# Attention kernel: query/key projection split by operand into full-bank passes, probability transposes moved to one PSUM bank, and the input rounding moved to ScalarE with deeper prefetch

A Trainium2 kernel in raw Bass, reviewed for correctness before it was run.

## The reference

~~~python
import numpy as np
import jax
import jax.numpy as jnp
def _softmax(x, axis=-1):
    return jax.nn.softmax(x, axis=axis)
def _gelu(x):
    return jax.nn.gelu(x, approximate=True)
def _silu(x):
    return jax.nn.silu(x)
def _sigmoid(x):
    return jax.nn.sigmoid(x)
def _layernorm(x, axis=-1, eps=1e-05):
    m = jnp.mean(x, axis=axis, keepdims=True)
    v = jnp.var(x, axis=axis, keepdims=True)
    return (x - m) / jnp.sqrt(v + eps)
def _scatter_add(tgt, idx, src, axis=0):
    return tgt.at[idx].add(src)
def _segment_sum(src, seg, n):
    return jax.ops.segment_sum(src, seg, n)
kernel_name = 'mk_rec_standalone_d1_rec_r8_585824'
def setup_inputs(seed: int=0):
    np.random.seed(seed)
    _w = jnp.asarray
    def _rec_inputs():
        import jax
        import jax.numpy as jnp
        _rk = jax.random.key(seed)
        r_x = -0.000154596 + 0.999967 * jax.random.normal(jax.random.fold_in(_rk, 1), (2048, 64, 128), jnp.float32)
        return r_x
    r_x = _rec_inputs()
    def _L0_rec_setup():
        import jax, jax.numpy as jnp
        import numpy as np
        B, F, E = (2048, 64, 128)
        ATT_D, HEADS = (32, 4)
        def _split_heads(t):
            b, f, _ = t.shape
            return t.reshape(b, f, HEADS, ATT_D).transpose(2, 0, 1, 3)
        key = jax.random.key(seed)
        k0, k1, k2, k3, k4 = jax.random.split(key, 5)
        return {'x': jax.random.normal(k0, (B, F, E), dtype=jnp.float32), 'W_query': jax.random.normal(k1, (E, ATT_D * HEADS), dtype=jnp.float32) * 0.05, 'W_key': jax.random.normal(k2, (E, ATT_D * HEADS), dtype=jnp.float32) * 0.05, 'W_value': jax.random.normal(k3, (E, ATT_D * HEADS), dtype=jnp.float32) * 0.05, 'W_res': jax.random.normal(k4, (E, ATT_D * HEADS), dtype=jnp.float32) * 0.05}
    _L0_rec_all = _L0_rec_setup()
    _L0_rec_in = {k: v for k, v in _L0_rec_all.items() if k in ('W_query', 'W_key', 'W_value', 'W_res')}
    del _L0_rec_all
    return {'r_x': r_x, 'L0_rec_W_query': _L0_rec_in['W_query'], 'L0_rec_W_key': _L0_rec_in['W_key'], 'L0_rec_W_value': _L0_rec_in['W_value'], 'L0_rec_W_res': _L0_rec_in['W_res']}
def reference(r_x, L0_rec_W_query, L0_rec_W_key, L0_rec_W_value, L0_rec_W_res):
    import jax
    import jax.numpy as jnp
    def _L0_rec_ref(x, W_query, W_key, W_value, W_res):
        import jax, jax.numpy as jnp
        import numpy as np
        B, F, E = (2048, 64, 128)
        ATT_D, HEADS = (32, 4)
        def _split_heads(t):
            b, f, _ = t.shape
            return t.reshape(b, f, HEADS, ATT_D).transpose(2, 0, 1, 3)
        q = _split_heads(jnp.einsum('bfe,ed->bfd', x, W_query))
        k = _split_heads(jnp.einsum('bfe,ed->bfd', x, W_key))
        v = _split_heads(jnp.einsum('bfe,ed->bfd', x, W_value))
        scores = jnp.einsum('hbqd,hbkd->hbqk', q, k)
        attn = jax.nn.softmax(scores, axis=-1)
        out = jnp.einsum('hbqk,hbkd->hbqd', attn, v)
        out = out.transpose(1, 2, 0, 3).reshape(x.shape[0], x.shape[1], HEADS * ATT_D)
        out = out + jnp.einsum('bfe,ed->bfd', x, W_res)
        return jax.nn.relu(out)
    y = _L0_rec_ref(r_x, L0_rec_W_query, L0_rec_W_key, L0_rec_W_value, L0_rec_W_res)
    return y
_drawn_inputs = setup_inputs
def setup_inputs(seed=0):
    import zlib
    import numpy as np
    out = dict(_drawn_inputs(seed))
    spreads = {}
    factors = {}
    for name, (base, spread) in spreads.items():
        noise = np.random.default_rng([zlib.crc32(name.encode()), seed]).standard_normal(out[name].shape)
        drawn = base * np.exp(spread * noise) if base else spread * noise
        out[name] = jnp.asarray(drawn.astype(out[name].dtype))
    for name, factor in factors.items():
        out[name] = (out[name] * factor).astype(out[name].dtype)
    return out
~~~

## The kernel before

This version passed the check below.

~~~python
from contextlib import ExitStack
import concourse.bass as bass
from concourse import mybir
F32 = mybir.dt.float32
F32R = mybir.dt.float32r
ALU = mybir.AluOpType
ACT = mybir.ActivationFunctionType
AX_X = mybir.AxisListType.X
P = 128
HEADS = 4
D = 32
F = 64
BLK = 32
PAIRS = 2
SEQS = 2
TILES = 4
HALF = 2
BANK = 512
TOK = TILES * P
HTOK = HALF * P
VW = D + 1
OW = D + 2
O_AT = TILES * F
RING = 4
def attention_program(nc, x, w_query, w_key, w_value, w_res, out):
    B, _, E = x.shape
    COLS = HEADS * D
    assert E == P and COLS == P and x.shape[1] == F and F * SEQS == P
    N = B // (SEQS * TILES)
    assert N * SEQS * TILES == B and N % RING == 0 and N > 2 * RING
    x_blocks = x.rearrange("(n u s) (g t) (b i) -> n b t (u s g) i", u=TILES, s=SEQS, t=BLK, i=BLK)
    out_bodies = out.rearrange("(n u s) f e -> n (s f) u e", u=TILES, s=SEQS)
    with ExitStack() as ctx:
        def sb(name, shape, dt=F32):
            return ctx.enter_context(nc.sbuf_tensor(name, shape, dt))
        def banks(name, n=1):
            return ctx.enter_context(nc.psum_tensor(name, [P, n * BANK], F32))
        def sem(name):
            return ctx.enter_context(nc.semaphore(name))
        ident = sb("ident", [P, P])
        w_raw = sb("w_raw", [P, 4, COLS])
        w_hi = sb("w_hi", [P, 4, COLS], F32R)
        w_lo = sb("w_lo", [P, 4, COLS], F32R)
        x_in = sb("x_in", [P, 2, TOK])
        x_t = sb("x_t", [P, TOK])
        x_hi = [sb(f"x_hi{n}", [P, TOK], F32R) for n in range(RING)]
        x_lo = [sb(f"x_lo{n}", [P, TOK], F32R) for n in range(RING)]
        y = sb("y", [P, 2, TILES, COLS])
        qk = sb("qk", [P, 2, 2, HTOK])
        vr = [sb(f"vr{n}", [P, 2, 4, HALF, PAIRS, VW]) for n in range(RING)]
        v_rows = [sb(f"v_rows{n}", [P, 2, HALF, PAIRS, VW]) for n in range(2)]
        row_max = sb("row_max", [P, HEADS * TILES])
        shifted = sb("shifted", [P, TILES, HEADS, F])
        probs = sb("probs", [P, TILES, HEADS, F])
        probs_t = sb("probs_t", [P, 2, HALF * PAIRS, P])
        inv_sum = sb("inv_sum", [P, HEADS, TILES])
        attn = sb("attn", [P, 2, TILES, HEADS, D])
        ps_so = banks("ps_so", HEADS)
        ps_qk, ps_vr, ps_pt = banks("ps_qk"), banks("ps_vr"), banks("ps_pt", 2)
        w_loaded = sem("w_loaded")
        x_loaded = [sem(f"x_loaded{n}") for n in range(2)]
        y_stored = [sem(f"y_stored{n}") for n in range(2)]
        ident_zero, ident_ready = sem("ident_zero"), sem("ident_ready")
        ones_ready = sem("ones_ready")
        whi_ready, wlo_ready = sem("whi_ready"), sem("wlo_ready")
        xt_done, xhi_ready, xlo_ready = sem("xt_done"), sem("xhi_ready"), sem("xlo_ready")
        s_done, max_ready, shifted_ready, probs_ready = sem("s_done"), sem("max_ready"), sem("shifted_ready"), sem("probs_ready")
        v_moved = sem("v_moved")
        o_done, inv_ready, attn_ready, y_ready = sem("o_done"), sem("inv_ready"), sem("attn_ready"), sem("y_ready")
        qk_done, qk_ready = sem("qk_done"), sem("qk_ready")
        vr_done, vr_ready = sem("vr_done"), sem("vr_ready")
        pt_done, pt_ready, sum_ready = sem("pt_done"), sem("pt_ready"), sem("sum_ready")
        block = ctx.enter_context(nc.Block())
        def run(step):
            for i in range(N + 2):
                step(i, i % RING)
        def run_looped(engine, step):
            for i in range(RING):
                step(i, i)
            with engine.Fori(1, N // RING - 1) as ring:
                for n in range(RING):
                    step(ring * RING + n, n)
            for i in range(N - RING, N + 2):
                step(i, i % RING)
        def has(i):
            return not isinstance(i, int) or 0 <= i < N
        def halves(i, a):
            return i * 2 + a + 1
        def dma_count(i, n, each):
            return (i - n % 2) * (8 * each) + 16 * each
        @block.sync
        def _(sp):
            def load(i, n):
                for b in range(E // BLK):
                    sp.dma_start(x_in[b * BLK:(b + 1) * BLK, n % 2].rearrange("t (c i) -> t c i", i=BLK),
                                 x_blocks[i, b]).then_inc(x_loaded[n % 2], 16)
            def step(i, n):
                if has(i + 4):
                    sp.wait_ge(xt_done, i + 3)
                    load(i + 4, n)
                if has(i - 2):
                    sp.wait_ge(y_ready, i - 1)
                    sp.dma_start(out_bodies[i - 2], y[:, n % 2]).then_inc(y_stored[n % 2], 16)
            for i in range(4):
                if i >= 2:
                    sp.wait_ge(xt_done, i - 1)
                load(i, i)
            run(step)
            for n in range(2):
                sp.wait_ge(y_stored[n], 8 * N)
        @block.gpsimd
        def _(pool):
            def step(i, n):
                if has(i - 2):
                    pool.wait_ge(attn_ready, i - 1)
                    if has(i - 4):
                        pool.wait_ge(y_stored[n % 2], dma_count(i - 4, n, 1))
                    for a in range(2):
                        nc.gpsimd.tensor_tensor(
                            y[:, n % 2, a * HALF:(a + 1) * HALF].rearrange("k t (p j d) -> k j (t p) d", j=2, d=D),
                            attn[:, n % 2, a * HALF:(a + 1) * HALF].rearrange("k t (p j) d -> k j (t p) d", j=2),
                            vr[(n + 2) % RING][:, a, 2:4, :, :, 0:D].rearrange("k j t p d -> k j (t p) d"),
                            ALU.add).then_inc(sum_ready, 1)
                    pool.wait_ge(sum_ready, halves(i - 2, 1))
                    nc.gpsimd.tensor_scalar(y[:, n % 2], y[:, n % 2], 0.0, None, ALU.max).then_inc(y_ready, 1)
                if has(i):
                    pool.wait_ge(vr_ready, halves(i, 1))
                    if has(i - 2):
                        pool.wait_ge(o_done, i - 1)
                    if has(i - 2):
                        pool.wait_ge(y_ready, i - 1)
                    for j in range(2):
                        other = slice((1 - j) * F, (2 - j) * F)
                        nc.gpsimd.tensor_copy(
                            v_rows[n % 2][j * F:(j + 1) * F].rearrange("k a t p d -> k a (t p d)"),
                            vr[n][other, :, j].rearrange("k a t p d -> k a (t p d)")).then_inc(v_moved, 1)
                        pool.wait_ge(v_moved, i * 2 + j + 1)
            nc.gpsimd.memset(ident[:, :], 0.0).then_inc(ident_zero, 1)
            for n in range(RING):
                last = nc.gpsimd.memset(vr[n][:, :, :, :, :, :], 1.0)
            last.then_inc(ones_ready, 1)
            pool.wait_ge(ident_zero, 1)
            nc.gpsimd.affine_select(out=ident[:, :], in_=ident[:, :], compare_op=ALU.not_equal, fill=1.0, base=0,
                                    pattern=[[-1, P]], channel_multiplier=1).then_inc(ident_ready, 1)
            run(step)
        @block.tensor
        def _(pe):
            def project_qk(i, n, a):
                pe.wait_ge(xlo_ready, i + 1)
                if a == 1 or has(i - 1):
                    pe.wait_ge(qk_ready, halves(i, a) - 1)
                tok = slice(a * HTOK, (a + 1) * HTOK)
                for w in range(2):
                    ps = ps_qk[:, w * HTOK:(w + 1) * HTOK]
                    nc.tensor.matmul(ps, w_hi[:, w, :], x_hi[n][:, tok], start=True, stop=False)
                    nc.tensor.matmul(ps, w_lo[:, w, :], x_hi[n][:, tok], start=False, stop=False)
                    last = nc.tensor.matmul(ps, w_hi[:, w, :], x_lo[n][:, tok], start=False, stop=True)
                last.then_inc(qk_done, 1)
            def project_vr(i, n, a, tiles=range(HALF)):
                if tiles[0] == 0 and (a == 1 or has(i - 1)):
                    pe.wait_ge(vr_ready, halves(i, a) - 1)
                w_vr_hi = w_hi[:, 2:4, :].rearrange("p w c -> p (w c)")
                w_vr_lo = w_lo[:, 2:4, :].rearrange("p w c -> p (w c)")
                for t in tiles:
                    ps = ps_vr[:, t * 2 * COLS:(t + 1) * 2 * COLS]
                    tok = slice((a * HALF + t) * P, (a * HALF + t + 1) * P)
                    nc.tensor.matmul(ps, x_hi[n][:, tok], w_vr_hi, start=True, stop=False)
                    nc.tensor.matmul(ps, x_hi[n][:, tok], w_vr_lo, start=False, stop=False)
                    last = nc.tensor.matmul(ps, x_lo[n][:, tok], w_vr_hi, start=False, stop=True)
                if t == HALF - 1:
                    last.then_inc(vr_done, 1)
            def score(i):
                for u in range(TILES):
                    for s in range(SEQS):
                        for h in range(HEADS):
                            a, b = u // HALF, u % HALF * SEQS + s
                            rows, at = slice(h * D, (h + 1) * D), h * BANK + u * F
                            last = nc.tensor.matmul(
                                ps_so[s * F:(s + 1) * F, at:at + F], qk[rows, a, 0, b * F:(b + 1) * F],
                                qk[rows, a, 1, b * F:(b + 1) * F], start=True, stop=True)
                last.then_inc(s_done, 1)
            def transpose_probs(i, a):
                if has(i - 1):
                    pe.wait_ge(pt_ready, halves(i - 1, a))
                for t in range(HALF):
                    for p in range(PAIRS):
                        c, pair = t * PAIRS + p, probs[:, a * HALF + t, p * 2:p * 2 + 2, :].rearrange("q j f -> q (j f)")
                        last = nc.tensor.transpose(ps_pt[:, a * BANK + c * P:a * BANK + (c + 1) * P], pair, ident[:, :])
                last.then_inc(pt_done, 1)
            def weigh_values(i, n, a):
                for t in range(HALF):
                    for p in range(PAIRS):
                        for j in range(2):
                            for s in range(SEQS):
                                rows = slice(j * F, (j + 1) * F)
                                at = (p * 2 + j) * BANK + O_AT + (a * HALF + t) * OW
                                v = vr[n][rows, a, j, t, p, :] if s == j else v_rows[n % 2][rows, a, t, p, :]
                                last = nc.tensor.matmul(
                                    ps_so[s * F:(s + 1) * F, at:at + VW],
                                    probs_t[rows, a, t * PAIRS + p, s * F:(s + 1) * F],
                                    v, start=True, stop=True)
                return last
            def step(i, n):
                if has(i - 2):
                    weigh_values(i - 2, (n + 2) % RING, 0)
                    weigh_values(i - 2, (n + 2) % RING, 1).then_inc(o_done, 1)
                if has(i):
                    pe.wait_ge(qk_ready, halves(i, 1))
                    score(i)
                if has(i - 1):
                    pe.wait_ge(probs_ready, i)
                    transpose_probs(i - 1, 0)
                    transpose_probs(i - 1, 1)
                if has(i + 1):
                    project_qk(i + 1, (n + 1) % RING, 0)
                if has(i):
                    project_vr(i, n, 0)
                if has(i + 1):
                    project_qk(i + 1, (n + 1) % RING, 1)
                if has(i):
                    project_vr(i, n, 1, range(0, 1))
                if has(i):
                    pe.wait_ge(shifted_ready, i + 1)
                if has(i - 2):
                    pe.wait_ge(attn_ready, i - 1)
                if has(i - 1):
                    pe.wait_ge(pt_ready, halves(i - 1, 1))
                    pe.wait_ge(v_moved, (i - 1) * 2 + 2)
                if has(i):
                    project_vr(i, n, 1, range(1, HALF))
            pe.wait_ge(ident_ready, 1)
            pe.wait_ge(wlo_ready, 1)
            project_qk(0, 0, 0)
            project_qk(0, 0, 1)
            run_looped(pe, step)
        @block.scalar
        def _(act):
            def copy_qk(i, a):
                act.wait_ge(qk_done, halves(i, a))
                if has(i - 1):
                    act.wait_ge(s_done, i)
                nc.scalar.copy(qk[:, a].rearrange("p w t -> p (w t)"), ps_qk[:, :]).then_inc(qk_ready, 1)
            def copy_vr(i, n, a):
                act.wait_ge(vr_done, halves(i, a))
                if has(i - 4):
                    act.wait_ge(v_moved, i * 2 - 6)
                    act.wait_ge(o_done, i - 3)
                    act.wait_ge(sum_ready, halves(i - 4, a))
                nc.scalar.copy(
                    vr[n][:, a, :, :, :, 0:D],
                    ps_vr[:, :].rearrange("k (t j p d) -> k j t p d", t=HALF, j=4, p=PAIRS)).then_inc(vr_ready, 1)
            def copy_pt(i, a):
                act.wait_ge(pt_done, halves(i, a))
                if has(i - 1):
                    act.wait_ge(o_done, i)
                nc.scalar.copy(probs_t[:, a].rearrange("p c q -> p (c q)"), ps_pt[:, a * BANK:(a + 1) * BANK]).then_inc(pt_ready, 1)
            def step(i, n):
                if has(i - 1):
                    copy_pt(i - 1, 0)
                    copy_pt(i - 1, 1)
                if has(i + 1):
                    copy_qk(i + 1, 0)
                if has(i):
                    copy_vr(i, n, 0)
                if has(i + 1):
                    copy_qk(i + 1, 1)
                if has(i):
                    act.wait_ge(shifted_ready, i + 1)
                    if has(i - 1):
                        act.wait_ge(pt_done, halves(i - 1, 1))
                    nc.scalar.activation(probs[:, :].rearrange("q u h f -> q (u h f)"),
                                         shifted[:, :].rearrange("q u h f -> q (u h f)"),
                                         ACT.Exp).then_inc(probs_ready, 1)
                    copy_vr(i, n, 1)
            for w, weight in enumerate((w_query, w_key)):
                act.dma_start(w_raw[:, w, :], weight).then_inc(w_loaded, 16)
            for w, weight in ((2, w_value), (3, w_res)):
                for j in range(2):
                    act.dma_start(w_raw[:, w, j * F:(j + 1) * F].rearrange("e (p d) -> e p d", p=PAIRS),
                                  weight.rearrange("e (p j d) -> e j p d", p=PAIRS, j=2)[:, j]).then_inc(w_loaded, 16)
            act.wait_ge(w_loaded, 96)
            nc.scalar.copy(w_hi[:, :, :], w_raw[:, :, :]).then_inc(whi_ready, 1)
            act.wait_ge(ones_ready, 1)
            copy_qk(0, 0)
            copy_qk(0, 1)
            run(step)
        @block.vector
        def _(dve):
            def split_x(i, n):
                dve.wait_ge(x_loaded[n % 2], dma_count(i, n, 4))
                if has(i - 1):
                    dve.wait_ge(xlo_ready, i)
                nc.vector.transpose(x_t[:, :], x_in[:, n % 2]).then_inc(xt_done, 1)
                dve.wait_ge(xt_done, i + 1)
                if has(i - 4):
                    dve.wait_ge(vr_done, halves(i - 4, 1))
                nc.vector.tensor_copy(x_hi[n][:, :], x_t[:, :]).then_inc(xhi_ready, 1)
                dve.wait_ge(xhi_ready, i + 1)
                nc.vector.tensor_tensor(x_lo[n][:, :], x_t[:, :], x_hi[n][:, :].bitcast(F32),
                                        ALU.subtract).then_inc(xlo_ready, 1)
            def step(i, n):
                bank = ps_so[:, :].rearrange("q (h c) -> q h c", h=HEADS)
                scores = bank[:, :, 0:O_AT].rearrange("q h (u f) -> q h u f", f=F)
                heads = bank[:, :, O_AT:O_AT + TILES * OW].rearrange("q h (u d) -> q h u d", d=OW)
                if has(i):
                    dve.wait_ge(s_done, i + 1)
                    nc.vector.reduce_max(row_max[:, :].rearrange("q (h u) -> q h u", h=HEADS), scores,
                                         AX_X).then_inc(max_ready, 1)
                    dve.wait_ge(max_ready, i + 1)
                    if has(i - 1):
                        dve.wait_ge(probs_ready, i)
                    nc.vector.tensor_tensor(shifted[:, :].rearrange("q u h f -> q h u f"), scores,
                                            row_max[:, :].rearrange("q (h u) -> q h u", h=HEADS).unsqueeze(3)
                                            .to_broadcast([P, HEADS, TILES, F]),
                                            ALU.subtract).then_inc(shifted_ready, 1)
                if has(i - 2):
                    dve.wait_ge(o_done, i - 1)
                    nc.vector.reciprocal(inv_sum[:, :, :], heads[:, :, :, D]).then_inc(inv_ready, 1)
                    dve.wait_ge(inv_ready, i - 1)
                    if has(i - 4):
                        dve.wait_ge(sum_ready, halves(i - 4, 1))
                    nc.vector.tensor_tensor(
                        attn[:, n % 2].rearrange("q u h d -> q h u d"), heads[:, :, :, 0:D],
                        inv_sum[:, :, :].unsqueeze(3).to_broadcast([P, HEADS, TILES, D]),
                        ALU.mult).then_inc(attn_ready, 1)
                if has(i + 2):
                    split_x(i + 2, (n + 2) % RING)
            dve.wait_ge(whi_ready, 1)
            nc.vector.tensor_tensor(w_lo[:, :, :], w_raw[:, :, :], w_hi[:, :, :].bitcast(F32),
                                    ALU.subtract).then_inc(wlo_ready, 1)
            split_x(0, 0)
            split_x(1, 1)
            run(step)
_INS = ["r_x", "L0_rec_W_query", "L0_rec_W_key", "L0_rec_W_value", "L0_rec_W_res"]
def kernel(**inputs):
    import numpy as _np
    import concourse.bacc as _bacc
    from concourse import mybir as _mybir
    from concourse.bass_utils import run_bass_kernel_spmd as _run
    nc = _bacc.Bacc("TRN2", target_bir_lowering=False, num_devices=1)
    arrays, args = {}, []
    for name in _INS:
        a = _np.ascontiguousarray(inputs[name])
        arrays[f"in_{name}_dram"] = a
        args.append(nc.dram_tensor(f"in_{name}_dram", a.shape, _mybir.dt.from_np(a.dtype), kind="ExternalInput").ap())
    shape = inputs["r_x"].shape
    out = nc.dram_tensor("out_0_dram", shape, _mybir.dt.float32, kind="ExternalOutput").ap()
    attention_program(nc, *args, out)
    r = _run(nc, [arrays], core_ids=[0])
    return r.results[0]["out_0_dram"]
~~~

## The change

The change rebalances the engines of a software-pipelined attention kernel. Queries and keys are each projected for all 512 tokens into their own PSUM bank, with separate done/ready semaphores, so three wide matmuls per operand replace six half-width ones. The bank this needs is freed by letting both halves of the probability transposes take turns in a single bank, with a value projection placed between them. The rounding of x to float32r moves from VectorE to ScalarE. A double-buffered `x_t` and one more step of lookahead let the x transpose run ahead of the subtraction that makes `x_lo`.

~~~diff
--- before.py
+++ after.py
@@ -41,13 +41,13 @@
         w_raw = sb("w_raw", [P, 4, COLS])
         w_hi = sb("w_hi", [P, 4, COLS], F32R)
         w_lo = sb("w_lo", [P, 4, COLS], F32R)
         x_in = sb("x_in", [P, 2, TOK])
-        x_t = sb("x_t", [P, TOK])
+        x_t = [sb(f"x_t{n}", [P, TOK]) for n in range(2)]
         x_hi = [sb(f"x_hi{n}", [P, TOK], F32R) for n in range(RING)]
         x_lo = [sb(f"x_lo{n}", [P, TOK], F32R) for n in range(RING)]
         y = sb("y", [P, 2, TILES, COLS])
-        qk = sb("qk", [P, 2, 2, HTOK])
+        qk = sb("qk", [P, 2, TOK])
         vr = [sb(f"vr{n}", [P, 2, 4, HALF, PAIRS, VW]) for n in range(RING)]
         v_rows = [sb(f"v_rows{n}", [P, 2, HALF, PAIRS, VW]) for n in range(2)]
         row_max = sb("row_max", [P, HEADS * TILES])
         shifted = sb("shifted", [P, TILES, HEADS, F])
@@ -55,9 +55,9 @@
         probs_t = sb("probs_t", [P, 2, HALF * PAIRS, P])
         inv_sum = sb("inv_sum", [P, HEADS, TILES])
         attn = sb("attn", [P, 2, TILES, HEADS, D])
         ps_so = banks("ps_so", HEADS)
-        ps_qk, ps_vr, ps_pt = banks("ps_qk"), banks("ps_vr"), banks("ps_pt", 2)
+        ps_qk, ps_vr, ps_pt = banks("ps_qk", 2), banks("ps_vr"), banks("ps_pt")
         w_loaded = sem("w_loaded")
         x_loaded = [sem(f"x_loaded{n}") for n in range(2)]
         y_stored = [sem(f"y_stored{n}") for n in range(2)]
         ident_zero, ident_ready = sem("ident_zero"), sem("ident_ready")
@@ -66,9 +66,9 @@
         xt_done, xhi_ready, xlo_ready = sem("xt_done"), sem("xhi_ready"), sem("xlo_ready")
         s_done, max_ready, shifted_ready, probs_ready = sem("s_done"), sem("max_ready"), sem("shifted_ready"), sem("probs_ready")
         v_moved = sem("v_moved")
         o_done, inv_ready, attn_ready, y_ready = sem("o_done"), sem("inv_ready"), sem("attn_ready"), sem("y_ready")
-        qk_done, qk_ready = sem("qk_done"), sem("qk_ready")
+        q_done, q_ready, k_done, k_ready = sem("q_done"), sem("q_ready"), sem("k_done"), sem("k_ready")
         vr_done, vr_ready = sem("vr_done"), sem("vr_ready")
         pt_done, pt_ready, sum_ready = sem("pt_done"), sem("pt_ready"), sem("sum_ready")
         block = ctx.enter_context(nc.Block())
         def run(step):
@@ -94,15 +94,15 @@
                 for b in range(E // BLK):
                     sp.dma_start(x_in[b * BLK:(b + 1) * BLK, n % 2].rearrange("t (c i) -> t c i", i=BLK),
                                  x_blocks[i, b]).then_inc(x_loaded[n % 2], 16)
             def step(i, n):
-                if has(i + 4):
-                    sp.wait_ge(xt_done, i + 3)
-                    load(i + 4, n)
+                if has(i + 5):
+                    sp.wait_ge(xt_done, i + 4)
+                    load(i + 5, n + 1)
                 if has(i - 2):
                     sp.wait_ge(y_ready, i - 1)
                     sp.dma_start(out_bodies[i - 2], y[:, n % 2]).then_inc(y_stored[n % 2], 16)
-            for i in range(4):
+            for i in range(5):
                 if i >= 2:
                     sp.wait_ge(xt_done, i - 1)
                 load(i, i)
             run(step)
@@ -144,19 +144,19 @@
                                     pattern=[[-1, P]], channel_multiplier=1).then_inc(ident_ready, 1)
             run(step)
         @block.tensor
         def _(pe):
-            def project_qk(i, n, a):
+            def project(i, n, w, copied, done):
+                if has(i - 1):
+                    pe.wait_ge(copied, i)
+                ps = ps_qk[:, w * BANK:(w + 1) * BANK]
+                nc.tensor.matmul(ps, w_hi[:, w, :], x_hi[n][:, :], start=True, stop=False)
+                nc.tensor.matmul(ps, w_lo[:, w, :], x_hi[n][:, :], start=False, stop=False)
+                nc.tensor.matmul(ps, w_hi[:, w, :], x_lo[n][:, :], start=False, stop=True).then_inc(done, 1)
+            def project_qk(i, n):
                 pe.wait_ge(xlo_ready, i + 1)
-                if a == 1 or has(i - 1):
-                    pe.wait_ge(qk_ready, halves(i, a) - 1)
-                tok = slice(a * HTOK, (a + 1) * HTOK)
-                for w in range(2):
-                    ps = ps_qk[:, w * HTOK:(w + 1) * HTOK]
-                    nc.tensor.matmul(ps, w_hi[:, w, :], x_hi[n][:, tok], start=True, stop=False)
-                    nc.tensor.matmul(ps, w_lo[:, w, :], x_hi[n][:, tok], start=False, stop=False)
-                    last = nc.tensor.matmul(ps, w_hi[:, w, :], x_lo[n][:, tok], start=False, stop=True)
-                last.then_inc(qk_done, 1)
+                project(i, n, 0, q_ready, q_done)
+                project(i, n, 1, k_ready, k_done)
             def project_vr(i, n, a, tiles=range(HALF)):
                 if tiles[0] == 0 and (a == 1 or has(i - 1)):
                     pe.wait_ge(vr_ready, halves(i, a) - 1)
                 w_vr_hi = w_hi[:, 2:4, :].rearrange("p w c -> p (w c)")
@@ -172,21 +172,20 @@
             def score(i):
                 for u in range(TILES):
                     for s in range(SEQS):
                         for h in range(HEADS):
-                            a, b = u // HALF, u % HALF * SEQS + s
+                            tok = slice(u * P + s * F, u * P + (s + 1) * F)
                             rows, at = slice(h * D, (h + 1) * D), h * BANK + u * F
                             last = nc.tensor.matmul(
-                                ps_so[s * F:(s + 1) * F, at:at + F], qk[rows, a, 0, b * F:(b + 1) * F],
-                                qk[rows, a, 1, b * F:(b + 1) * F], start=True, stop=True)
+                                ps_so[s * F:(s + 1) * F, at:at + F], qk[rows, 0, tok], qk[rows, 1, tok], start=True, stop=True)
                 last.then_inc(s_done, 1)
             def transpose_probs(i, a):
-                if has(i - 1):
-                    pe.wait_ge(pt_ready, halves(i - 1, a))
+                if a == 1 or has(i - 1):
+                    pe.wait_ge(pt_ready, halves(i, a) - 1)
                 for t in range(HALF):
                     for p in range(PAIRS):
                         c, pair = t * PAIRS + p, probs[:, a * HALF + t, p * 2:p * 2 + 2, :].rearrange("q j f -> q (j f)")
-                        last = nc.tensor.transpose(ps_pt[:, a * BANK + c * P:a * BANK + (c + 1) * P], pair, ident[:, :])
+                        last = nc.tensor.transpose(ps_pt[:, c * P:(c + 1) * P], pair, ident[:, :])
                 last.then_inc(pt_done, 1)
             def weigh_values(i, n, a):
                 for t in range(HALF):
                     for p in range(PAIRS):
@@ -204,20 +203,19 @@
                 if has(i - 2):
                     weigh_values(i - 2, (n + 2) % RING, 0)
                     weigh_values(i - 2, (n + 2) % RING, 1).then_inc(o_done, 1)
                 if has(i):
-                    pe.wait_ge(qk_ready, halves(i, 1))
+                    pe.wait_ge(k_ready, i + 1)
                     score(i)
                 if has(i - 1):
                     pe.wait_ge(probs_ready, i)
                     transpose_probs(i - 1, 0)
+                if has(i):
+                    project_vr(i, n, 0)
+                if has(i - 1):
                     transpose_probs(i - 1, 1)
                 if has(i + 1):
-                    project_qk(i + 1, (n + 1) % RING, 0)
-                if has(i):
-                    project_vr(i, n, 0)
-                if has(i + 1):
-                    project_qk(i + 1, (n + 1) % RING, 1)
+                    project_qk(i + 1, (n + 1) % RING)
                 if has(i):
                     project_vr(i, n, 1, range(0, 1))
                 if has(i):
                     pe.wait_ge(shifted_ready, i + 1)
@@ -229,18 +227,22 @@
                 if has(i):
                     project_vr(i, n, 1, range(1, HALF))
             pe.wait_ge(ident_ready, 1)
             pe.wait_ge(wlo_ready, 1)
-            project_qk(0, 0, 0)
-            project_qk(0, 0, 1)
+            project_qk(0, 0)
             run_looped(pe, step)
         @block.scalar
         def _(act):
-            def copy_qk(i, a):
-                act.wait_ge(qk_done, halves(i, a))
-                if has(i - 1):
+            def copy_qk(i, w, done, ready):
+                act.wait_ge(done, i + 1)
+                if w == 0 and has(i - 1):
                     act.wait_ge(s_done, i)
-                nc.scalar.copy(qk[:, a].rearrange("p w t -> p (w t)"), ps_qk[:, :]).then_inc(qk_ready, 1)
+                nc.scalar.copy(qk[:, w, :], ps_qk[:, w * BANK:(w + 1) * BANK]).then_inc(ready, 1)
+            def round_x(i, n):
+                act.wait_ge(xt_done, i + 1)
+                if has(i - 4):
+                    act.wait_ge(vr_done, halves(i - 4, 1))
+                nc.scalar.copy(x_hi[n][:, :], x_t[n % 2][:, :]).then_inc(xhi_ready, 1)
             def copy_vr(i, n, a):
                 act.wait_ge(vr_done, halves(i, a))
                 if has(i - 4):
                     act.wait_ge(v_moved, i * 2 - 6)
@@ -252,19 +254,21 @@
             def copy_pt(i, a):
                 act.wait_ge(pt_done, halves(i, a))
                 if has(i - 1):
                     act.wait_ge(o_done, i)
-                nc.scalar.copy(probs_t[:, a].rearrange("p c q -> p (c q)"), ps_pt[:, a * BANK:(a + 1) * BANK]).then_inc(pt_ready, 1)
-            def step(i, n):
+                nc.scalar.copy(probs_t[:, a].rearrange("p c q -> p (c q)"), ps_pt[:, :]).then_inc(pt_ready, 1)
+            def step(i, n):
+                if has(i + 2):
+                    round_x(i + 2, (n + 2) % RING)
                 if has(i - 1):
                     copy_pt(i - 1, 0)
+                if has(i):
+                    copy_vr(i, n, 0)
+                if has(i - 1):
                     copy_pt(i - 1, 1)
                 if has(i + 1):
-                    copy_qk(i + 1, 0)
-                if has(i):
-                    copy_vr(i, n, 0)
-                if has(i + 1):
-                    copy_qk(i + 1, 1)
+                    copy_qk(i + 1, 0, q_done, q_ready)
+                    copy_qk(i + 1, 1, k_done, k_ready)
                 if has(i):
                     act.wait_ge(shifted_ready, i + 1)
                     if has(i - 1):
                         act.wait_ge(pt_done, halves(i - 1, 1))
@@ -280,24 +284,23 @@
                                   weight.rearrange("e (p j d) -> e j p d", p=PAIRS, j=2)[:, j]).then_inc(w_loaded, 16)
             act.wait_ge(w_loaded, 96)
             nc.scalar.copy(w_hi[:, :, :], w_raw[:, :, :]).then_inc(whi_ready, 1)
             act.wait_ge(ones_ready, 1)
-            copy_qk(0, 0)
-            copy_qk(0, 1)
+            round_x(0, 0)
+            round_x(1, 1)
+            copy_qk(0, 0, q_done, q_ready)
+            copy_qk(0, 1, k_done, k_ready)
             run(step)
         @block.vector
         def _(dve):
-            def split_x(i, n):
+            def transpose_x(i, n):
                 dve.wait_ge(x_loaded[n % 2], dma_count(i, n, 4))
-                if has(i - 1):
-                    dve.wait_ge(xlo_ready, i)
-                nc.vector.transpose(x_t[:, :], x_in[:, n % 2]).then_inc(xt_done, 1)
-                dve.wait_ge(xt_done, i + 1)
-                if has(i - 4):
-                    dve.wait_ge(vr_done, halves(i - 4, 1))
-                nc.vector.tensor_copy(x_hi[n][:, :], x_t[:, :]).then_inc(xhi_ready, 1)
+                if has(i - 2):
+                    dve.wait_ge(xlo_ready, i - 1)
+                nc.vector.transpose(x_t[n % 2][:, :], x_in[:, n % 2]).then_inc(xt_done, 1)
+            def rest_of_x(i, n):
                 dve.wait_ge(xhi_ready, i + 1)
-                nc.vector.tensor_tensor(x_lo[n][:, :], x_t[:, :], x_hi[n][:, :].bitcast(F32),
+                nc.vector.tensor_tensor(x_lo[n][:, :], x_t[n % 2][:, :], x_hi[n][:, :].bitcast(F32),
                                         ALU.subtract).then_inc(xlo_ready, 1)
             def step(i, n):
                 bank = ps_so[:, :].rearrange("q (h c) -> q h c", h=HEADS)
                 scores = bank[:, :, 0:O_AT].rearrange("q h (u f) -> q h u f", f=F)
@@ -323,14 +326,19 @@
                         attn[:, n % 2].rearrange("q u h d -> q h u d"), heads[:, :, :, 0:D],
                         inv_sum[:, :, :].unsqueeze(3).to_broadcast([P, HEADS, TILES, D]),
                         ALU.mult).then_inc(attn_ready, 1)
                 if has(i + 2):
-                    split_x(i + 2, (n + 2) % RING)
+                    rest_of_x(i + 2, (n + 2) % RING)
+                if has(i + 3):
+                    transpose_x(i + 3, n + 3)
             dve.wait_ge(whi_ready, 1)
             nc.vector.tensor_tensor(w_lo[:, :, :], w_raw[:, :, :], w_hi[:, :, :].bitcast(F32),
                                     ALU.subtract).then_inc(wlo_ready, 1)
-            split_x(0, 0)
-            split_x(1, 1)
+            transpose_x(0, 0)
+            transpose_x(1, 1)
+            rest_of_x(0, 0)
+            rest_of_x(1, 1)
+            transpose_x(2, 2)
             run(step)
 _INS = ["r_x", "L0_rec_W_query", "L0_rec_W_key", "L0_rec_W_value", "L0_rec_W_res"]
 def kernel(**inputs):
     import numpy as _np
~~~

## The check

The check is the build for the chip, then a run in the instruction-level simulator with its race detector on. The run must end, and the outputs must be finite and agree with the reference within bounds. The ways it can end:

A. it passes
B. a data race: two accesses to the same memory (SBUF, PSUM or DRAM) that nothing orders, a PSUM bank conflict among them
C. a semaphore race: a wait that different increments can meet, or an increment or clear that is not ordered with a wait and can change what the wait sees
D. deadlock or hang: instructions wait on each other for ever, whether the build finds the cycle, the simulator stops, or the run times out
E. NaN or inf turns up in an output or on the way
F. wrong values: finite, but they differ from the reference by more than the check allows
G. a read of memory that was never written or still holds another tile's data, or an access out of bounds
H. the build refuses the kernel: no space, an operand or instruction that the hardware rules do not allow, or a check of the builder such as low-precision accumulation
I. the chip stops the program with an error

## The review, before the run

N = 2048 / 8 = 256. All shared sequences below were followed at i = 0, 1, a middle i, and i = N-1 to N+1.

**PSUM space.** `ps_so` 4, `ps_qk` 2, `ps_vr` 1 and `ps_pt` 1 make exactly 8 banks. Each projection writes 512 fp32 columns, one full bank, which the Trainium skill's PSUM page gives as the limit of a matmul output.

**`qk` and its single wait (least trusted).** `score(i)` reads both `qk[rows, 0, tok]` and `qk[rows, 1, tok]`, but PE waits only on `k_ready, i + 1`. The latest `q_ready` wait before it, in `project_qk(i)`, covers only copy i-1.
- Safety rests on ScalarE finishing the q copy before the k copy, which it issues right after. The PSUM page calls the ScalarE queue strict FIFO, with updates firing on completion.
- The passing version already leaned on the same rule. Four `vr` memsets on GpSimd signal only through `last.then_inc(ones_ready, 1)`, and PE's final `last.then_inc` calls cover many matmuls.
- Overwrite: the q copy waits `s_done, i`, and the k copy sits behind it on ScalarE.

**`ps_qk`.** `project` waits `copied, i`, so the copy of step i-1 has left that bank. The copy waits `done, i + 1`. Q and K use different banks, so copying q while k is projected does not collide.

**`ps_pt`, now one bank.** The transposes of (i, a) wait `halves(i, a) - 1`. That is 2i for a=0, after `copy_pt(i-1, 1)`, and 2i+1 for a=1, after `copy_pt(i, 0)`. Each copy waits 2i+a+1 on `pt_done`. Writes and reads alternate strictly.

**Deadlock.** PE now runs transpose 0, value projection 0, transpose 1, then q/k. ScalarE runs copy_pt 0, copy_vr 0, copy_pt 1, then q, k. The orders match.
- `round_x(i+2)` heads ScalarE step i and needs `xt_done` i+3, incremented at the end of VectorE step i-1. That step needs `round_x(i+1)`, from ScalarE step i-1.
- Its `vr_done` requirement, 2i-2, comes from PE step i-2. No cycle appears.
- Prologue: transposes 0 and 1, rounds 0 and 1, subtractions 0 and 1, then transpose 2. `load(4)` waits `xt_done` 3, which transpose 2 supplies.

**`x_in`.** `load(i+5, n+1)` uses slot (i+5)%2, last read by transpose i+3, and waits `xt_done, i + 4`. `dma_count(3, 3, 4)` = 128 = two loads of four DMAs at 16. A load is issued only after the previous load on that semaphore was fully counted.

**`x_t`.** Transpose i waits `xlo_ready, i - 1`, so `rest_of_x(i-2)` is done. That subtraction itself waited for `round_x(i-2)`, so both readers are finished.

**`x_hi`, `x_lo` ring of four.** `round_x` waits `vr_done, halves(i - 4, 1)`, which follows PE's last read of trip i-4. `rest_of_x` no longer waits on it directly but inherits it through `xhi_ready`. PE inherits ScalarE's write through `xlo_ready`. The earlier version relied on such chains too: PE's last `vr` reads are ordered through `v_moved`.

**Counts at the ends.** Loads 0–4 plus 5–255, transposes 0–2 plus 3–255, rounds and subtractions 0–1 plus 2–255, projections 0 plus 1–255. All give 256. PE's dynamic loop covers i = 4..251, where every neighbouring trip exists, so `has` returning True is right.

**Layouts.** Tokens are ordered u·128 + s·64 + f, and `slice(u * P + s * F, ...)` selects exactly that. `n % 2` and `n + 3` preserve slot parity.

**Dtypes and numerics.** ScalarE writing a float32r tile already occurs for `w_hi`. The residual is taken from the rounded tile, so the three-product scheme is unchanged. The scores remain fp32.

**Unchanged and rechecked.** `ps_so` is protected by `shifted_ready` and `attn_ready`, `probs` by `pt_done`, `probs_t` by `o_done`, and `vr` by `v_moved`, `o_done` and `sum_ready`. ScalarE touches no bank of `ps_so`. SBUF use is far below capacity, and the two extra semaphores fit.

Chances: A 88%, B 5%, C 1%, D 2%, E 0.5%, F 1.5%, G 0.5%, H 1%, I 0.5%.

Forecast: A

## The result

The version passed the check. It also gave the right result on a Trainium2 chip.

## Why

No run isolates one part of the change, so the explanation comes from the code. The pass and the right chip result agree with it.

**The single wait before `score`.** PE runs `pe.wait_ge(k_ready, i + 1)` and then reads both operands of `qk`.
- ScalarE issues `copy_qk(i + 1, 0, q_done, q_ready)` directly before `copy_qk(i + 1, 1, k_done, k_ready)`. The k increment on completion therefore comes after the q copy, given an engine that finishes its instructions in order.
- The earlier passing version already used this rule for the four memsets behind `last.then_inc(ones_ready, 1)`.
- For reuse, only the q copy waits `s_done, i`. The k copy stands behind it in the same queue.
- Issuing the k copy first, with the waits unchanged, would break the first direction: `k_ready` would no longer cover q (not run). The k copy would also no longer stand behind the `s_done` wait, and reuse of its half of `qk` would rest on `k_done`, which PE signals after it has issued the scores of the trip before.

**One bank for two transposes.** `pe.wait_ge(pt_ready, halves(i, a) - 1)` asks for 2i at a=0 and 2i+1 at a=1. The second value exists only after `copy_pt(i, 0)` has emptied the bank. The old wait, `halves(i - 1, a)`, asks for 2i at a=1. That value is already there before `copy_pt(i, 0)`, so the second half could overwrite unread data or collide with the copy (not run).

**The loop between VectorE and ScalarE.**
- In ScalarE step i, `round_x(i + 2, ...)` comes first and needs `xt_done` at i+3.
- In VectorE step i-1, `rest_of_x(i + 1)` comes before `transpose_x(i + 2)`, which supplies that count.
- That `rest_of_x` needs `round_x(i + 1)`, which heads ScalarE step i-1. Each turn of the chain goes back one step, and it ends in the prologue.

The prologue line `transpose_x(2, 2)` is essential. In VectorE step 0, `rest_of_x(2)` precedes the next transpose and waits for `round_x(2)`. That round waits for `xt_done` at 3. Without the line the count would stay at 2, and both engines would wait for ever (not run).

**`x_t`.** A transpose of trip i writes slot i%2 and waits `xlo_ready, i - 1`, which means the subtraction of trip i-2 has ended. That subtraction had waited `xhi_ready, i - 1`, so ScalarE's read had ended as well. With these waits and a single buffer, the prologue's `transpose_x(1, 1)`, which has no `xlo_ready` wait, could overwrite trip 0 before it was rounded and subtracted (not run).

**`x_in`.** `load(i + 5, n + 1)` writes the slot that transpose i+3 reads, and `sp.wait_ge(xt_done, i + 4)` means that this transpose is done. The old count of i+3 would cover only transpose i+2 (not run). Transpose i+3 had also waited for its own load in full, so increments of two loads never mix on one `x_loaded` semaphore.

**The `x_hi` and `x_lo` ring.** `round_x` waits `vr_done, halves(i - 4, 1)`, after PE's last read of that slot. The write of `x_lo` inherits this through `xhi_ready`, and PE inherits both writes through `xlo_ready`.

**Space and values.** The PSUM banks are 4 + 2 + 1 + 1 = 8. `slice(u * P + s * F, u * P + (s + 1) * F)` picks the same tokens as the old half-and-block index. `x_lo` is still the difference from the rounded tile, so the three products stay consistent whichever engine rounds.

The evidence does not settle how the race detector treats completion order within one engine in general. It shows only that these uses were accepted. Error margins and speed are not shown.

## On a chip

A simulator pass leaves open the real timing between engines. The check counts a PSUM bank conflict as a race; on a chip, the skill's PSUM page says, two engines that meet in one bank and quadrant raise an error status and mostly get wrong data, rather than a stall. Here the chip also gave the right result, so no sign of such a meeting is reported; beyond that, the code relies on its semaphore lines to keep the engines apart.

## The review in hindsight

The forecast was right. The step that decided it was the treatment of `pe.wait_ge(k_ready, i + 1)`. The review saw that no wait covers the q copy of the same trip, and closed the gap with ScalarE's issue order. It then found the same reliance in the version that had passed, in the memsets behind `last.then_inc(ones_ready, 1)`. That made the argument more than a guess about the race detector.

The other decisive step was "Writes and reads alternate strictly" for `ps_pt`, backed by the counts 2i, 2i+1 and 2i+a+1. The deadlock argument followed the chain from `round_x(i+2)` to `transpose_x` and back to the step before, down to the prologue's `transpose 2`. No real flaw appears in these steps.

## What to carry to other kernels

When one semaphore is split in two and a consumer waits on only one of them, find the line that makes the other write finish first; here it was the issue order of two copies on one engine. When two buffers are merged into one, recompute each wait so that the second writer waits for the first reader of the same trip, and the first writer for the second reader of the trip before. When lookahead grows by a step, recount the prologue, the wait before each buffer is used again and the first trip, since one missing prologue instruction can stop two engines.
